# A change to a kernel

A Trainium2 kernel in Tile for eight cores. Each change is traced through the code before it is run; then its result is given, and at the end why.

## The inputs

From the reference program:

~~~python
kernel_name = 'mk_seq_postln_d1_jaxref_r4_942cfd'
~~~

The reference program's inputs, by name, type and shape, before any split over the cores:

~~~text
L0_attn_x: bfloat16 [4, 2048, 256]
L0_attn_sin: bfloat16 [1369, 16]
L0_attn_cos: bfloat16 [1369, 16]
L0_attn_w_qkv: bfloat16 [256, 768]
L0_attn_b_qkv: bfloat16 [768]
L0_attn_w_proj: bfloat16 [256, 256]
L0_attn_b_proj: bfloat16 [256]
L0_ffn_w_gate: bfloat16 [704, 256]
L0_ffn_w_up: bfloat16 [704, 256]
L0_ffn_w_down: bfloat16 [256, 704]
~~~

## The kernel

This version passes the check below.

~~~python
import concourse.bass as bass
import concourse.tile as tile
from concourse import mybir
from concourse.masks import make_identity
F32 = mybir.dt.float32
BF16 = mybir.dt.bfloat16
I32 = mybir.dt.int32
ALU = mybir.AluOpType
ACTF = mybir.ActivationFunctionType
AX = mybir.AxisListType
N_TOK, C, H, DH = 2048, 256, 16, 16
N_ROPE = 1369
PREFIX = N_TOK - N_ROPE
OWN = N_TOK // 2
INTER = 704
GROUP = [list(range(8))]
ALL = ("core_a", "core_b", "hbm")
def input_shard_spec():
    return {
        "L0_attn_x": (("core_a", "core_b"), None, None),
        "L0_ffn_w_gate": (ALL, None),
        "L0_ffn_w_up": (ALL, None),
        "L0_ffn_w_down": (ALL, None),
    }
def kernel(tc, ins, outs):
    nc = tc.nc
    x = ins["L0_attn_x"]
    cos, sin = ins["L0_attn_cos"], ins["L0_attn_sin"]
    w_qkv, b_qkv = ins["L0_attn_w_qkv"], ins["L0_attn_b_qkv"]
    w_proj, b_proj = ins["L0_attn_w_proj"], ins["L0_attn_b_proj"]
    w_gate, w_up, w_down = ins["L0_ffn_w_gate"], ins["L0_ffn_w_up"], ins["L0_ffn_w_down"]
    out = outs[0]
    V, S, G, T, SY = nc.vector, nc.scalar, nc.gpsimd, nc.tensor, nc.sync
    from contextlib import ExitStack
    with ExitStack() as es:
        pool = lambda **k: es.enter_context(tc.tile_pool(**k))
        cst = pool(name="cst", bufs=1)
        dram = pool(name="dram", bufs=1, space=bass.MemoryType.DRAM)
        wk = pool(name="wk", bufs=2)
        pP = pool(name="pP", bufs=14)
        psS = es.enter_context(tc.psum_pool(name="psS", bufs=3))
        psO = es.enter_context(tc.psum_pool(name="psO", bufs=1))
        psM = es.enter_context(tc.psum_pool(name="psM", bufs=1))
        pid = SY.partition_id()
        half = pid % 2
        vpid = V.partition_id()
        vhalf = vpid % 2
        csn = cst.tile([128, 2, 16, DH], BF16, name="csn")
        V.memset(csn[:, 0], 1.0)
        V.memset(csn[:, 1], 0.0)
        p0, j0 = PREFIX // 16, PREFIX % 16
        for i, src in ((0, cos), (1, sin)):
            S.dma_start(
                out=csn[p0 + 1 : 128, i],
                in_=src[16 - j0 : N_ROPE, :].rearrange("(p j) d -> p j d", j=16),
            )
            S.dma_start(out=csn[p0 : p0 + 1, i, j0:16, :], in_=src[0 : 16 - j0, :].unsqueeze(0))
        xn = cst.tile([128, 16, C], BF16, name="xn")
        xv = x[0, :, :].rearrange("(p j) c -> p j c", j=16)
        wqkv = cst.tile([128, 2, 3 * C], BF16, name="wqkv")
        wv_ = w_qkv[:, :].rearrange("(c p) n -> p c n", p=128)
        for q in range(4):
            hf = half if q < 2 else (1 - half)
            SY.dma_start(
                out=xn[:, q * 4 : q * 4 + 4, :],
                in_=xv[:, bass.ds(hf * 8 + (q % 2) * 4, 4), :],
            )
            if q == 0:
                S.dma_start(out=wqkv[:, :, 0 : 2 * C], in_=wv_[:, :, 0 : 2 * C])
        bqkv = cst.tile([1, 3 * C], BF16, name="bqkv")
        S.dma_start(out=bqkv[:], in_=b_qkv[:].unsqueeze(0))
        S.dma_start(out=wqkv[:, :, 2 * C : 3 * C], in_=wv_[:, :, 2 * C : 3 * C])
        bv_bc = cst.tile([128, C], BF16, name="bv_bc")
        SY.dma_start(out=bv_bc[:], in_=b_qkv[2 * C : 3 * C].partition_broadcast(128))
        bp_bc = cst.tile([128, C], BF16, name="bp_bc")
        SY.dma_start(out=bp_bc[:], in_=b_proj[:].partition_broadcast(128))
        wp = cst.tile([128, 2, C], BF16, name="wp")
        SY.dma_start(out=wp[:], in_=w_proj[:, :].rearrange("(c p) n -> p c n", p=128))
        wgu = cst.tile([88, 2, C], BF16, name="wgu")
        SY.dma_start(out=wgu[:, 0, :], in_=w_gate[:, :])
        SY.dma_start(out=wgu[:, 1, :], in_=w_up[:, :])
        wd = cst.tile([32, INTER], BF16, name="wd")
        SY.dma_start(out=wd[:], in_=w_down[:, :])
        es.enter_context(tc.manual_schedule(engines={
            mybir.EngineType.PE, mybir.EngineType.Activation, mybir.EngineType.DVE, mybir.EngineType.Pool}))
        ident = cst.tile([128, 128], BF16, name="ident")
        make_identity(nc, ident[:])
        identf = cst.tile([128, 128], F32, name="identf")
        one1 = cst.tile([1, 1], BF16, name="one1")
        G.memset(one1[:], 1.0)
        warm = cst.tile([1, 1], F32, name="warm")
        S.activation(warm[:], one1[:], ACTF.Exp)
        mhalf = cst.tile([128, 8], F32, name="mhalf")
        xT = [cst.tile([128, 2, 512], BF16, name=f"xT{i}") for i in range(4)]
        Tt = [cst.tile([128, 512], BF16, name=f"Tt{i}") for i in range(4)]
        KT = [[cst.tile([128, 512], BF16, name=f"KT{h}_{i}") for i in range(4)] for h in range(4)]
        QT = [[cst.tile([128, 512], BF16, name=f"QT{h}_{i}") for i in range(2)] for h in range(4)]
        vA = [cst.tile([128, 4, H, 32], BF16, name=f"vA{i}") for i in range(4)]
        tn = [cst.tile([128, 4, 4, 2, DH], BF16, name=f"tn{i}") for i in range(4)]
        bx = cst.tile([128, 8, C], F32, name="bx")
        bias_row = cst.tile([1, 2, H, 32], BF16, name="bias_row")
        wQK = [cst.tile([128, 2, H, 32], BF16, name=f"wqk{i}") for i in range(2)]
        bqk = cst.tile([128, 8], F32, name="bqk")
        def spread(eng, dst, src):
            eng.tensor_copy(dst[..., 0:16], src)
            eng.tensor_scalar(out=dst[..., 16:24], in0=src[..., 8:16], scalar1=-1.0, scalar2=0.0, op0=ALU.mult, op1=ALU.add)
            eng.tensor_copy(dst[..., 24:32], src[..., 0:8])
        for i in range(2):
            b_ = bqkv[:, i * C : (i + 1) * C].rearrange("p (h d) -> p h d", d=DH)
            d_ = bias_row[:, i]
            G.tensor_copy(d_[:, :, 0:16], b_)
            G.tensor_scalar(out=d_[:, :, 16:24], in0=b_[:, :, 8:16], scalar1=-1.0, scalar2=0.0, op0=ALU.mult, op1=ALU.add)
            G.tensor_copy(d_[:, :, 24:32], b_[:, :, 0:8])
        G.tensor_copy(identf[:], ident[:])
        G.memset(mhalf[:], -0.5)
        for k in range(4):
            G.memset(vA[k][:, :, :, 16:32], 0.0)
            G.memset(vA[k][:, :, :, 16:17], 1.0)
        def w_prep(i):
            for c in range(2):
                src = wqkv[:, c, i * C : (i + 1) * C].rearrange("p (h d) -> p h d", d=DH)
                d_ = wQK[i][:, c]
                V.tensor_copy(d_[:, :, 0:16], src)
                V.tensor_scalar(out=d_[:, :, 16:24], in0=src[:, :, 8:16], scalar1=-1.0, scalar2=None, op0=ALU.mult)
                V.tensor_copy(d_[:, :, 24:32], src[:, :, 0:8])
        dup = cst.tile([128, 4, 2, DH], BF16, name="dup")
        idv = ident[:].rearrange("p (g e d) -> p g e d", g=4, e=2)
        for e in range(2):
            V.tensor_tensor(out=dup[:, :, e, :], in0=idv[:, :, 0, :], in1=idv[:, :, 1, :], op=ALU.add)
        def psum(slot, shape, dt, name):
            if slot == "S":
                return psS.tile(shape, dt, name=name, tag="S")
            return psM.tile(shape, dt, name=name, tag="M")
        def tn_build(pc):
            hf = vhalf if pc < 2 else (1 - vhalf)
            for i in range(2):
                V.tensor_copy(
                    tn[pc][:, :, :, i, :],
                    csn[:, i, bass.ds(hf * 8 + (pc % 2) * 4, 4), :].unsqueeze(2).to_broadcast([128, 4, 4, DH]),
                )
        def do_T(pc, eng, slot="S"):
            ps = psum(slot, [128, 4, 128], BF16, "tps")
            for j in range(4):
                T.transpose(ps[:, j, :], tn[pc][:, j].rearrange("p g i d -> p (g i d)"), ident[:])
            f = S.copy if eng == "S" else V.tensor_copy
            f(Tt[pc][:], ps[:].rearrange("p j t -> p (j t)"))
        def do_xT(pc, eng, slot="S"):
            ps = psum(slot, [128, 2, 4, 128], BF16, "xps")
            for j in range(4):
                for c in range(2):
                    T.transpose(ps[:, c, j, :], xn[:, pc * 4 + j, c * 128 : c * 128 + 128], ident[:])
            f = S.copy if eng == "S" else V.tensor_copy
            f(xT[pc][:], ps[:].rearrange("p c j t -> p c (j t)"))
        def qk_mm(i, hg, pc, slot):
            ps = psum(slot, [128, 512], F32, "qkps")
            for c in range(2):
                T.matmul(
                    ps[:], lhsT=wQK[i][:, c, hg * 4 : hg * 4 + 4, :].rearrange("p h e -> p (h e)"),
                    rhs=xT[pc][:, c, :], start=(c == 0), stop=(c == 1),
                )
            return ps
        def do_K(hg, pc, slot="M"):
            ps = qk_mm(1, hg, pc, slot)
            V.scalar_tensor_tensor(
                out=KT[hg][pc][:], in0=ps[:], scalar=bqk[:, 4 + hg : 5 + hg], in1=Tt[pc][:], op0=ALU.add, op1=ALU.mult
            )
        def gen_Q(hg, pc, slot="M", eng="V"):
            yield ("M", 0.6)
            ps = qk_mm(0, hg, pc, slot)
            qq = wk.tile([128, 512], BF16, name="qq", tag="qq")
            V.scalar_tensor_tensor(
                out=qq[:], in0=ps[:], scalar=bqk[:, hg : hg + 1], in1=Tt[pc][:], op0=ALU.add, op1=ALU.mult
            )
            yield ("M", 0.6)
            ps2 = psum(slot, [128, 512], F32, "qdps")
            T.matmul(ps2[:], lhsT=dup[:].rearrange("p g e d -> p (g e d)"), rhs=qq[:], start=True, stop=True)
            (S.copy if eng == "S" else V.tensor_copy)(QT[hg][pc][:], ps2[:])
        def do_TX(pc):
            ps = psS.tile([128, 2, 1024], BF16, name="txps", tag="S")
            for j in range(4):
                T.transpose(ps[:, 0, j * 128 : j * 128 + 128], tn[pc][:, j].rearrange("p g i d -> p (g i d)"), ident[:])
            for j in range(4):
                for c in range(2):
                    o = (c * 4 + j) * 128
                    T.transpose(ps[:, 1, o : o + 128], xn[:, pc * 4 + j, c * 128 : c * 128 + 128], ident[:])
            V.tensor_copy(Tt[pc][:], ps[:, 0, 0:512])
            V.tensor_copy(xT[pc][:], ps[:, 1].rearrange("p (c t) -> p c t", c=2))
        def do_V4(pc):
            ps = psS.tile([128, 4, C], F32, name="vps", tag="S")
            for j in range(4):
                for c in range(2):
                    T.matmul(
                        ps[:, j], lhsT=xT[pc][:, c, j * 128 : j * 128 + 128],
                        rhs=wqkv[:, c, 2 * C : 3 * C], start=(c == 0), stop=(c == 1),
                    )
            V.tensor_tensor(
                out=vA[pc][:, :, :, 0:16], in0=ps[:].rearrange("p j (h d) -> p j h d", d=DH),
                in1=bv_bc[:].rearrange("p (h d) -> p h d", d=DH).unsqueeze(1).to_broadcast([128, 4, H, DH]), op=ALU.add,
            )
        us = lambda n: (70 + n) / 960.0
        def gen_quant(src, dst, P, nb, tg, half_scale=False):
            n = nb * 16
            yield ("D", us(n) + 0.4)
            am = wk.tile([P, nb], F32, name="am" + tg, tag="am" + tg)
            sc = wk.tile([P, nb], F32, name="sc" + tg, tag="sc" + tg)
            rc = wk.tile([P, nb], F32, name="rc" + tg, tag="rc" + tg)
            v = wk.tile([P, nb, 16], F32, name="v" + tg, tag="v" + tg)
            m = wk.tile([P, nb, 16], F32, name="m" + tg, tag="m" + tg)
            bc = lambda t: t[:].unsqueeze(2).to_broadcast([P, nb, 16])
            V.tensor_reduce(out=am[:], in_=src, axis=AX.X, op=ALU.max, apply_absolute_value=True)
            V.tensor_scalar(out=sc[:], in0=am[:], scalar1=(1.0 / 6.0) * (1 + 4e-7), scalar2=1e-12, op0=ALU.mult, op1=ALU.max)
            V.reciprocal(rc[:], sc[:])
            yield ("D", us(n) + us(n / 2))
            V.tensor_tensor(out=v[:], in0=src, in1=bc(rc), op=ALU.mult)
            V.tensor_scalar(out=m[:].bitcast(I32), in0=v[:].bitcast(I32), scalar1=0x7F800000, scalar2=None, op0=ALU.bitwise_and)
            yield ("D", us(n) + us(n / 2))
            V.tensor_scalar(out=m[:], in0=m[:], scalar1=1.0, scalar2=1.5 * 2.0**22, op0=ALU.max, op1=ALU.mult)
            V.tensor_tensor(out=v[:], in0=v[:], in1=m[:], op=ALU.add)
            yield ("D", 2 * us(n))
            V.tensor_tensor(out=v[:], in0=v[:], in1=m[:], op=ALU.subtract)
            if half_scale:
                V.tensor_scalar(out=sc[:], in0=sc[:], scalar1=0.5, scalar2=None, op0=ALU.mult)
            V.tensor_tensor(out=dst, in0=v[:], in1=bc(sc), op=ALU.mult)
        blk = lambda ap: ap.rearrange("p (b e) -> p b e", e=16)
        mine = cst.tile([128, 544], BF16, name="mine")
        every = cst.tile([128, 8, 544], BF16, name="every")
        DB = [(0, 128), (128, 256), (256, 352), (352, 480), (480, 608), (608, 704)]
        def gen_weights():
            gq = cst.tile([88, 2, C], BF16, name="gq")
            dq = cst.tile([32, INTER], BF16, name="dq")
            for i in range(2):
                yield from gen_quant(blk(wgu[:, i, :]), blk(gq[:, i, :]), 88, 16, "x", half_scale=(i == 1))
            yield from gen_quant(blk(wd[:]), blk(dq[:]), 32, 44, "h")
            yield ("M", 0.7)
            ps = psM.tile([128, 544], BF16, name="wps", tag="M")
            for i in range(2):
                for c in range(2):
                    T.transpose(ps[:, (i * 2 + c) * 88 : (i * 2 + c + 1) * 88], gq[:, i, c * 128 : c * 128 + 128], ident[0:88, 0:88])
            for c, (a, b) in enumerate(DB):
                T.transpose(ps[0 : b - a, 352 + c * 32 : 384 + c * 32], dq[:, a:b], ident[0:32, 0:32])
            V.memset(mine[96:128, :], 0.0)
            V.tensor_copy(mine[:, 0:352], ps[:, 0:352])
            for c, (a, b) in enumerate(DB):
                V.tensor_copy(mine[0 : b - a, 352 + c * 32 : 384 + c * 32], ps[0 : b - a, 352 + c * 32 : 384 + c * 32])
            with tc.collective(replica_groups=GROUP, shared_outs=[every[:]], sems=1) as cc:
                (recv,) = cc.sems
                cc.remote_dma_broadcast_einops(every[:], mine[:], remote_sem=recv, repeat="R p f -> S p R f")
                cc.wait_inc(recv, 16, acquire=[every[:]])
        CH = [(0, 256), (256, 256), (512, 256), (768, 128), (896, 128)]
        steps = []
        for ci, (q0, Q) in enumerate(CH):
            KS = 512 // Q
            for hg in range(4):
                for ktg in range(16 // KS):
                    for pr in range(2):
                        steps.append((ci, q0, Q, hg, ktg * KS, KS, pr))
        NP = len(steps) // 2
        oT = psO.tile([128, 2, 256], F32, name="oT", tag="O")
        sts, Ps, ops, onat = {}, {}, {}, {}
        def emit_S(i):
            if i >= len(steps):
                return
            ci, q0, Q, hg, kt0, KS, pr = steps[i]
            s = psS.tile([128, 2, 512], F32, name="sT", tag="S")
            qc = q0 % 512
            for k in range(KS):
                for gi in range(2):
                    r = 32 * (2 * pr + gi)
                    kt = kt0 + k
                    T.matmul(
                        s[:, gi, k * Q : (k + 1) * Q],
                        lhsT=KT[hg][kt // 4][r : r + 32, (kt % 4) * 128 : (kt % 4) * 128 + 128],
                        rhs=QT[hg][q0 // 512][r : r + 32, qc : qc + Q], start=True, stop=True,
                    )
            sts[i] = s
        def emit_E(i):
            p = pP.tile([128, 2, 512], BF16, name="pT", tag="P")
            S.activation(p[:], sts.pop(i)[:], ACTF.Exp, scale=0.25)
            Ps[i] = p
        def emit_PV(g):
            ci, q0, Q, hg, kt0, KS, _ = steps[2 * g]
            if kt0 == 0:
                ops[ci, hg] = oT[:, (ci * 4 + hg) % 2]
            o = ops[ci, hg]
            for k in range(KS):
                for pr in range(2):
                    p = Ps[2 * g + pr]
                    for gi in range(2):
                        h4 = 2 * pr + gi
                        kt = kt0 + k
                        T.matmul(
                            o[32 * h4 : 32 * h4 + 32, 0:Q], lhsT=vA[kt // 4][:, kt % 4, hg * 4 + h4, :],
                            rhs=p[:, gi, k * Q : (k + 1) * Q], start=(kt == 0), stop=(kt == 15),
                        )
            del Ps[2 * g], Ps[2 * g + 1]
            return kt0 + KS == 16
        def gen_finish_hg(ci, hg):
            q0, Q = CH[ci]
            nt = Q // 128
            o = ops.pop((ci, hg))
            if hg == 0:
                onat[ci] = wk.tile([128, nt, C], BF16, name="onat", tag="onat")
            yield ("D", us(Q))
            osb = wk.tile([128, Q], F32, name="osb", tag="osb")
            V.tensor_copy(osb[:], o[:, 0:Q])
            yield ("M", 0.5)
            ps = psM.tile([128, nt, 4, 32], F32, name="onps", tag="M")
            for t in range(nt):
                T.transpose(ps[:, t].rearrange("p g e -> p (g e)"), osb[:, t * 128 : t * 128 + 128], identf[:])
            rc = wk.tile([128, nt, 4], F32, name="rcl", tag="rcl")
            V.reciprocal(rc[:], ps[:, :, :, 16])
            V.tensor_tensor(
                out=onat[ci][:, :, hg * 64 : hg * 64 + 64].rearrange("p t (g d) -> p t g d", d=DH),
                in0=ps[:, :, :, 0:16], in1=rc[:].unsqueeze(3).to_broadcast([128, nt, 4, DH]), op=ALU.mult,
            )
        obs, left = {}, {}
        def gen_ln(src, dst, tg):
            yield ("D", us(256) + 0.3)
            st6 = wk.tile([128, 6], F32, name="st6" + tg, tag="st6" + tg)
            mv = wk.tile([128, 2], F32, name="mv" + tg, tag="mv" + tg)
            rs = wk.tile([128, 1], F32, name="rs" + tg, tag="rs" + tg)
            V.bn_stats(st6[:], src)
            V.bn_aggr(mv[:], st6[:])
            V.tensor_scalar(out=rs[:], in0=mv[:, 1:2], scalar1=1e-5, scalar2=None, op0=ALU.add)
            G.tensor_tensor(out=rs[:], in0=rs[:], in1=mhalf[:, 0:1], op=ALU.pow)
            yield ("D", us(256))
            V.tensor_scalar(out=dst, in0=src, scalar1=mv[:, 0:1], scalar2=rs[:], op0=ALU.subtract, op1=ALU.mult)
        def send_out(ci):
            q0, Q = CH[ci]
            nt, j = Q // 128, q0 // 128
            every_o = cst.tile([128, 8, nt, C], BF16, name="every_o", tag="every_o")
            with tc.collective(replica_groups=GROUP, shared_outs=[every_o[:]], sems=1) as cc:
                (recv,) = cc.sems
                cc.remote_dma_broadcast_einops(
                    every_o[:].rearrange("p r t c -> p r (t c)"), obs[ci][:].rearrange("p t c -> p (t c)"),
                    remote_sem=recv, repeat="R p f -> S p R f",
                )
                cc.wait_inc(recv, 16, acquire=[every_o[:]])
            dst = out[:, :, :].rearrange("b (p h j) c -> p b h j c", h=2, p=128)
            last = ci == len(CH) - 1
            for r in range(8):
                e = S if last and r % 2 else SY
                e.dma_start(out=dst[:, r // 2, r % 2, j : j + nt, :], in_=every_o[:, r])
        def gen_ffn(ci, t, later):
            q0, Q = CH[ci]
            nt, j = Q // 128, q0 // 128 + t
            if t == 0:
                obs[ci] = wk.tile([128, nt, C], BF16, name="ob", tag="ob")
                left[ci] = nt
            yield ("M", us(256))
            on = onat[ci]
            ps = psM.tile([128, 2, 128], BF16, name="otps", tag="M")
            for c in range(2):
                T.transpose(ps[:, c, :], on[:, t, c * 128 : c * 128 + 128], ident[:])
            oTb = wk.tile([128, 2, 128], BF16, name="oTb", tag="oTb")
            V.tensor_copy(oTb[:], ps[:])
            yield ("M", us(256))
            yp = psM.tile([128, C], F32, name="yp", tag="M")
            for c in range(2):
                T.matmul(yp[:], lhsT=oTb[:, c, :], rhs=wp[:, c, :], start=(c == 0), stop=(c == 1))
            y = wk.tile([128, C], F32, name="y", tag="y")
            V.tensor_tensor(out=y[:], in0=yp[:], in1=bx[:, j, :], op=ALU.add)
            x1 = wk.tile([128, C], F32, name="x1", tag="x1")
            yield from gen_ln(y[:], x1[:], "a")
            xq = wk.tile([128, C], BF16, name="xq", tag="xq")
            yield from gen_quant(blk(x1[:]), blk(xq[:]), 128, 16, "x")
            yield ("M", us(256))
            ps = psM.tile([128, 2, 128], BF16, name="xqps", tag="M")
            for c in range(2):
                T.transpose(ps[:, c, :], xq[:, c * 128 : c * 128 + 128], ident[:])
            xqT = wk.tile([128, 2, 128], BF16, name="xqT", tag="xqT")
            V.tensor_copy(xqT[:], ps[:])
            h = wk.tile([128, INTER], F32, name="h", tag="h")
            for s in range(2):
                yield ("G", 2 * us(352))
                gu = psS.tile([128, 2, 512], F32, name="gu", tag="S")
                for i in range(2):
                    for c in range(2):
                        o = (i * 2 + c) * 88
                        T.matmul(
                            gu[:, i, 0:352], lhsT=xqT[:, c, :], rhs=every[:, 4 * s : 4 * s + 4, o : o + 88],
                            start=(c == 0), stop=(c == 1),
                        )
                def fin(gu=gu, s=s):
                    th = wk.tile([128, 352], F32, name="th", tag="th")
                    S.activation(th[:], gu[:, 0, 0:352], ACTF.Tanh, scale=0.5)
                    V.scalar_tensor_tensor(
                        out=th[:], in0=th[:], scalar=1.0, in1=gu[:, 0, 0:352], op0=ALU.add, op1=ALU.mult
                    )
                    V.tensor_tensor(out=h[:, s * 352 : s * 352 + 352], in0=th[:], in1=gu[:, 1, 0:352], op=ALU.mult)
                later(fin)
            yield ("W", 0)
            hq = wk.tile([128, INTER], BF16, name="hq", tag="hq")
            yield from gen_quant(blk(h[:]), blk(hq[:]), 128, 44, "h")
            yield ("M", us(704))
            ps = psM.tile([128, 6, 128], BF16, name="hqps", tag="M")
            for c, (a, b) in enumerate(DB):
                T.transpose(ps[0 : b - a, c, :], hq[:, a:b], ident[:])
            hqT = wk.tile([128, 6, 128], BF16, name="hqT", tag="hqT")
            for c in (0, 3):
                V.tensor_copy(hqT[:, c : c + 2, :], ps[:, c : c + 2, :])
                V.tensor_copy(hqT[0:96, c + 2, :], ps[0:96, c + 2, :])
            yield ("M", us(256))
            y2 = psM.tile([128, C], F32, name="y2", tag="M")
            for c, (a, b) in enumerate(DB):
                T.matmul(
                    y2[:].rearrange("p (r n) -> p r n", r=8), lhsT=hqT[0 : b - a, c, :],
                    rhs=every[0 : b - a, :, 352 + c * 32 : 384 + c * 32], start=(c == 0), stop=(c == 5),
                )
            z = wk.tile([128, C], F32, name="z", tag="z")
            V.tensor_tensor(out=z[:], in0=y2[:], in1=x1[:], op=ALU.add)
            yield from gen_ln(z[:], obs[ci][:, t], "b")
            left[ci] -= 1
            if left[ci] == 0:
                send_out(ci)
        class Bg:
            def __init__(self, make):
                self.wait = 0
                self.gen = make(self)
                self.step()
            def step(self):
                self.next = next(self.gen, None)
            def run(self):
                while self.next:
                    self.step()
        tn_build(0)
        w_prep(1)
        w_prep(0)
        do_T(0, "S")
        do_xT(0, "V")
        bps = psM.tile([128, 8], F32, name="bps", tag="M")
        for i in range(2):
            for hg in range(4):
                T.matmul(
                    bps[:, i * 4 + hg : i * 4 + hg + 1],
                    lhsT=bias_row[:, i, hg * 4 : hg * 4 + 4, :].rearrange("p h e -> p (h e)"),
                    rhs=one1[:], start=True, stop=True,
                )
        V.tensor_copy(bqk[:], bps[:])
        gq0 = Bg(lambda b: gen_Q(0, 0, "S", "S"))
        gq0.step()
        do_K(0, 0, "S")
        gq0.run()
        emit_S(0)
        tn_build(1)
        do_TX(1)
        emit_S(1)
        emit_S(2)
        do_K(0, 1, "M")
        early = {0: [lambda: tn_build(2), lambda: do_TX(2), lambda: do_K(0, 2)],
                 1: [lambda: tn_build(3), lambda: do_TX(3), lambda: do_K(0, 3)],
                 2: [lambda: do_V4(0)], 4: [lambda: do_V4(1)], 6: [lambda: do_V4(2)], 8: [lambda: do_V4(3)]}
        def gen_K(hg):
            for pc in range(4):
                yield ("M", us(512))
                do_K(hg, pc)
        def gen_misc():
            yield ("D", 0)
            for j in range(8):
                G.tensor_tensor(out=bx[:, j, :], in0=xn[:, j, :], in1=bp_bc[:], op=ALU.add)
        from collections import deque
        gperiod = 0
        todo_T = deque()
        def later_for(b):
            def later(fn):
                b.wait += 1
                def f():
                    fn()
                    b.wait -= 1
                todo_T.append((gperiod + 2, f))
            return later
        bg = deque()
        for hg in range(1, 4):
            bg.append(lambda b, hg=hg: gen_Q(hg, 0))
            bg.append(lambda b, hg=hg: gen_K(hg))
        bg.append(lambda b: gen_misc())
        bg.append(lambda b: gen_weights())
        for hg in range(4):
            bg.append(lambda b, hg=hg: gen_Q(hg, 1))
        pri, act = [], []
        def on_pv(g):
            ci, q0, Q, hg, _, _, _ = steps[2 * g]
            pri.append(Bg(lambda b: gen_finish_hg(ci, hg)))
            if hg == 3:
                for t in range(Q // 128):
                    bg.append((lambda b, t=t: gen_ffn(ci, t, later_for(b)), pri[-1]))
        LAG = 4
        pv_next = 0
        credit = 0.0
        def background(g, mmax):
            nonlocal credit
            while len(act) < 2 and bg:
                e = bg[0]
                if isinstance(e, tuple):
                    if e[1].next:
                        break
                    e = e[0]
                bg.popleft()
                act.append(Bg(e))
            m_used = g_used = 0
            for b in list(pri) + list(act):
                while b.next:
                    kind, cost = b.next
                    if kind == "W":
                        if b.wait:
                            break
                        b.step()
                        continue
                    if credit <= 0:
                        break
                    if kind == "M":
                        if m_used >= mmax:
                            break
                        m_used += 1
                    elif kind == "G":
                        if g_used or g + 2 >= NP:
                            break
                        g_used += 1
                    credit -= cost
                    b.step()
            pri[:] = [b for b in pri if b.next]
            act[:] = [b for b in act if b.next]
        for g in range(NP):
            gperiod = g
            emit_E(2 * g)
            while todo_T and todo_T[0][0] <= g:
                todo_T.popleft()[1]()
            emit_E(2 * g + 1)
            emit_S(2 * g + 3)
            emit_S(2 * g + 4)
            lag = LAG if g < NP - 12 else max(1, LAG - (g - (NP - 12)) // 3)
            while pv_next <= g - lag:
                if emit_PV(pv_next):
                    on_pv(pv_next)
                pv_next += 1
            for fn in early.pop(g, []):
                fn()
            if g >= 1:
                credit = min(credit + 1.45, 2.0)
                background(g, 2 if g < 8 else 1)
        while pv_next < NP:
            if emit_PV(pv_next):
                on_pv(pv_next)
            pv_next += 1
        while todo_T:
            todo_T.popleft()[1]()
        while pri or act or bg:
            credit = 100.0
            gperiod = 0
            background(-10, 3)
            while todo_T:
                todo_T.popleft()[1]()
~~~

## The check

Each version is built for the chip and then run in the instruction-level simulator with its race detector on. The run must end, and the outputs must be finite and agree with the reference within bounds. A version can fail by a data race, a semaphore race, a deadlock, NaN or inf, wrong values, a read of memory that it has not written, or a refusal by the build. The simulator fills memory that was never written with NaN and refuses most reads of bytes that still belong to an earlier tile. Tile gives a tile its slot at its first write; tiles of one tag take their slots in the order in which the code first writes them, while other ready work may be reordered; a deadlock over slots is found when the kernel is built.

## Change 1, to the kernel above

~~~diff
--- before.py
+++ after.py
@@ -197,7 +197,7 @@
                 out=vA[pc][:, :, :, 0:16], in0=ps[:].rearrange("p j (h d) -> p j h d", d=DH),
                 in1=bv_bc[:].rearrange("p (h d) -> p h d", d=DH).unsqueeze(1).to_broadcast([128, 4, H, DH]), op=ALU.add,
             )
-        us = lambda n: (70 + n) / 960.0
+        us = lambda n: (70 + n) / 960.0 + 0.13
         def gen_quant(src, dst, P, nb, tg, half_scale=False):
             n = nb * 16
             yield ("D", us(n) + 0.4)
@@ -247,13 +247,14 @@
                 cc.remote_dma_broadcast_einops(every[:], mine[:], remote_sem=recv, repeat="R p f -> S p R f")
                 cc.wait_inc(recv, 16, acquire=[every[:]])
         CH = [(0, 256), (256, 256), (512, 256), (768, 128), (896, 128)]
+        order = [(ci, hg) for hg in range(4) for ci in (0, 1)] + [(ci, hg) for ci in (2, 3, 4) for hg in range(4)]
         steps = []
-        for ci, (q0, Q) in enumerate(CH):
+        for n, (ci, hg) in enumerate(order):
+            q0, Q = CH[ci]
             KS = 512 // Q
-            for hg in range(4):
-                for ktg in range(16 // KS):
-                    for pr in range(2):
-                        steps.append((ci, q0, Q, hg, ktg * KS, KS, pr))
+            for ktg in range(16 // KS):
+                for pr in range(2):
+                    steps.append((ci, q0, Q, hg, ktg * KS, KS, pr))
         NP = len(steps) // 2
         oT = psO.tile([128, 2, 256], F32, name="oT", tag="O")
         sts, Ps, ops, onat = {}, {}, {}, {}
@@ -261,6 +262,9 @@
             if i >= len(steps):
                 return
             ci, q0, Q, hg, kt0, KS, pr = steps[i]
+            for b in act + list(bg):
+                if isinstance(b, Bg) and b.key in ((hg, "K"), (hg, "Q", q0 // 512)):
+                    b.run()
             s = psS.tile([128, 2, 512], F32, name="sT", tag="S")
             qc = q0 % 512
             for k in range(KS):
@@ -280,7 +284,7 @@
         def emit_PV(g):
             ci, q0, Q, hg, kt0, KS, _ = steps[2 * g]
             if kt0 == 0:
-                ops[ci, hg] = oT[:, (ci * 4 + hg) % 2]
+                ops[ci, hg] = oT[:, order.index((ci, hg)) % 2]
             o = ops[ci, hg]
             for k in range(KS):
                 for pr in range(2):
@@ -299,7 +303,7 @@
             nt = Q // 128
             o = ops.pop((ci, hg))
             if hg == 0:
-                onat[ci] = wk.tile([128, nt, C], BF16, name="onat", tag="onat")
+                onat[ci] = wk.tile([128, nt, C], BF16, name="onat", tag="onat", bufs=4)
             yield ("D", us(Q))
             osb = wk.tile([128, Q], F32, name="osb", tag="osb")
             V.tensor_copy(osb[:], o[:, 0:Q])
@@ -323,12 +327,13 @@
             V.bn_aggr(mv[:], st6[:])
             V.tensor_scalar(out=rs[:], in0=mv[:, 1:2], scalar1=1e-5, scalar2=None, op0=ALU.add)
             G.tensor_tensor(out=rs[:], in0=rs[:], in1=mhalf[:, 0:1], op=ALU.pow)
+            yield ("L", 0.9)
             yield ("D", us(256))
             V.tensor_scalar(out=dst, in0=src, scalar1=mv[:, 0:1], scalar2=rs[:], op0=ALU.subtract, op1=ALU.mult)
         def send_out(ci):
             q0, Q = CH[ci]
             nt, j = Q // 128, q0 // 128
-            every_o = cst.tile([128, 8, nt, C], BF16, name="every_o", tag="every_o")
+            every_o = wk.tile([128, 8, nt, C], BF16, name="every_o", tag="every_o")
             with tc.collective(replica_groups=GROUP, shared_outs=[every_o[:]], sems=1) as cc:
                 (recv,) = cc.sems
                 cc.remote_dma_broadcast_einops(
@@ -345,7 +350,7 @@
             q0, Q = CH[ci]
             nt, j = Q // 128, q0 // 128 + t
             if t == 0:
-                obs[ci] = wk.tile([128, nt, C], BF16, name="ob", tag="ob")
+                obs[ci] = wk.tile([128, nt, C], BF16, name="ob", tag="ob", bufs=3)
                 left[ci] = nt
             yield ("M", us(256))
             on = onat[ci]
@@ -384,10 +389,12 @@
                 def fin(gu=gu, s=s):
                     th = wk.tile([128, 352], F32, name="th", tag="th")
                     S.activation(th[:], gu[:, 0, 0:352], ACTF.Tanh, scale=0.5)
-                    V.scalar_tensor_tensor(
-                        out=th[:], in0=th[:], scalar=1.0, in1=gu[:, 0, 0:352], op0=ALU.add, op1=ALU.mult
-                    )
-                    V.tensor_tensor(out=h[:, s * 352 : s * 352 + 352], in0=th[:], in1=gu[:, 1, 0:352], op=ALU.mult)
+                    def rest():
+                        V.scalar_tensor_tensor(
+                            out=th[:], in0=th[:], scalar=1.0, in1=gu[:, 0, 0:352], op0=ALU.add, op1=ALU.mult
+                        )
+                        V.tensor_tensor(out=h[:, s * 352 : s * 352 + 352], in0=th[:], in1=gu[:, 1, 0:352], op=ALU.mult)
+                    return rest
                 later(fin)
             yield ("W", 0)
             hq = wk.tile([128, INTER], BF16, name="hq", tag="hq")
@@ -413,9 +420,14 @@
             left[ci] -= 1
             if left[ci] == 0:
                 send_out(ci)
+        from collections import deque
+        bg = deque()
+        pri, act = [], []
         class Bg:
-            def __init__(self, make):
+            def __init__(self, make, key=None):
+                self.key = key
                 self.wait = 0
+                self.ready = 0.0
                 self.gen = make(self)
                 self.step()
             def step(self):
@@ -447,9 +459,11 @@
         emit_S(1)
         emit_S(2)
         do_K(0, 1, "M")
-        early = {0: [lambda: tn_build(2), lambda: do_TX(2), lambda: do_K(0, 2)],
-                 1: [lambda: tn_build(3), lambda: do_TX(3), lambda: do_K(0, 3)],
-                 2: [lambda: do_V4(0)], 4: [lambda: do_V4(1)], 6: [lambda: do_V4(2)], 8: [lambda: do_V4(3)]}
+        early = {
+            0: [(1.8, lambda: (tn_build(2), do_TX(2)))], 1: [(0.75, lambda: do_K(0, 2))],
+            2: [(1.8, lambda: (tn_build(3), do_TX(3)))], 3: [(0.75, lambda: do_K(0, 3)), (1.2, lambda: do_V4(0))],
+            5: [(1.2, lambda: do_V4(1))], 7: [(1.2, lambda: do_V4(2))], 9: [(1.2, lambda: do_V4(3))],
+        }
         def gen_K(hg):
             for pc in range(4):
                 yield ("M", us(512))
@@ -458,26 +472,27 @@
             yield ("D", 0)
             for j in range(8):
                 G.tensor_tensor(out=bx[:, j, :], in0=xn[:, j, :], in1=bp_bc[:], op=ALU.add)
-        from collections import deque
         gperiod = 0
         todo_T = deque()
         def later_for(b):
             def later(fn):
                 b.wait += 1
                 def f():
-                    fn()
-                    b.wait -= 1
+                    rest = fn()
+                    def r():
+                        rest()
+                        b.ready = clk["dve"] + 0.15
+                        b.wait -= 1
+                    return r
                 todo_T.append((gperiod + 2, f))
             return later
-        bg = deque()
         for hg in range(1, 4):
-            bg.append(lambda b, hg=hg: gen_Q(hg, 0))
-            bg.append(lambda b, hg=hg: gen_K(hg))
+            bg.append(Bg(lambda b, hg=hg: gen_Q(hg, 0), (hg, "Q", 0)))
+            bg.append(Bg(lambda b, hg=hg: gen_K(hg), (hg, "K")))
         bg.append(lambda b: gen_misc())
         bg.append(lambda b: gen_weights())
         for hg in range(4):
-            bg.append(lambda b, hg=hg: gen_Q(hg, 1))
-        pri, act = [], []
+            bg.append(Bg(lambda b, hg=hg: gen_Q(hg, 1), (hg, "Q", 1)))
         def on_pv(g):
             ci, q0, Q, hg, _, _, _ = steps[2 * g]
             pri.append(Bg(lambda b: gen_finish_hg(ci, hg)))
@@ -486,9 +501,11 @@
                     bg.append((lambda b, t=t: gen_ffn(ci, t, later_for(b)), pri[-1]))
         LAG = 4
         pv_next = 0
-        credit = 0.0
-        def background(g, mmax):
-            nonlocal credit
+        clk = {"act": 0.0, "dve": 0.0, "m": 0.0}
+        def spend(b, cost, at):
+            clk["dve"] = max(clk["dve"], at) + cost
+            b.ready = clk["dve"] + 0.15
+        def background(g, mmax, now, end, lim):
             while len(act) < 2 and bg:
                 e = bg[0]
                 if isinstance(e, tuple):
@@ -496,7 +513,7 @@
                         break
                     e = e[0]
                 bg.popleft()
-                act.append(Bg(e))
+                act.append(e if isinstance(e, Bg) else Bg(e))
             m_used = g_used = 0
             for b in list(pri) + list(act):
                 while b.next:
@@ -506,26 +523,38 @@
                             break
                         b.step()
                         continue
-                    if credit <= 0:
+                    if kind == "L":
+                        b.ready += cost
+                        b.step()
+                        continue
+                    at = end if kind in "MG" else max(clk["dve"], now)
+                    if b.ready > at or max(clk["dve"], at) + cost > lim:
                         break
                     if kind == "M":
-                        if m_used >= mmax:
+                        if m_used >= mmax or clk["m"] > at:
                             break
                         m_used += 1
+                        spend(b, cost, at + 0.3)
+                        clk["m"] = b.ready
                     elif kind == "G":
                         if g_used or g + 2 >= NP:
                             break
                         g_used += 1
-                    credit -= cost
+                    else:
+                        spend(b, cost, at)
                     b.step()
             pri[:] = [b for b in pri if b.next]
             act[:] = [b for b in act if b.next]
         for g in range(NP):
             gperiod = g
+            now = clk["act"]
             emit_E(2 * g)
+            fins = []
             while todo_T and todo_T[0][0] <= g:
-                todo_T.popleft()[1]()
+                fins.append(todo_T.popleft()[1]())
+                clk["act"] += 0.344
             emit_E(2 * g + 1)
+            end = clk["act"] = clk["act"] + 1.81
             emit_S(2 * g + 3)
             emit_S(2 * g + 4)
             lag = LAG if g < NP - 12 else max(1, LAG - (g - (NP - 12)) // 3)
@@ -533,20 +562,27 @@
                 if emit_PV(pv_next):
                     on_pv(pv_next)
                 pv_next += 1
-            for fn in early.pop(g, []):
+            for cost, fn in early.pop(g, []):
                 fn()
-            if g >= 1:
-                credit = min(credit + 1.45, 2.0)
-                background(g, 2 if g < 8 else 1)
+                clk["dve"] = max(clk["dve"], end) + cost
+            background(g, 2 if g < 8 else 1, now, end, now + 1.5 if fins else end + 1.5)
+            for fn in fins:
+                clk["dve"] = max(clk["dve"], now + 1.5) + 2 * us(352)
+                fn()
         while pv_next < NP:
             if emit_PV(pv_next):
                 on_pv(pv_next)
             pv_next += 1
         while todo_T:
-            todo_T.popleft()[1]()
+            todo_T.popleft()[1]()()
         while pri or act or bg:
-            credit = 100.0
             gperiod = 0
-            background(-10, 3)
+            for b in pri + act:
+                b.ready = 0
+            clk = {"act": 0.0, "dve": 0.0, "m": 0.0}
+            background(-10, 3, 0.0, 0.0, 1e9)
+            fins = []
             while todo_T:
-                todo_T.popleft()[1]()
+                fins.append(todo_T.popleft()[1]())
+            for fn in fins:
+                fn()
~~~

### Trace

1. Hunks in order.
 - `us` gains 0.13; it only feeds scheduling costs.
 - `steps` follows `order`: hg-major over ci 0 and 1, then ci 2, 3, 4.
 - `emit_S` force-runs keyed background items (writers of KT, QT; psM, `qq`).
 - The `oT` half comes from `order.index`.
 - `onat` gets bufs=4, `ob` bufs=3; `every_o` moves to `wk` (bufs=2).
 - `gen_ln` gains an "L" yield.
 - `fin` is split: Tanh first, then `rest` (th, gu, h).
 - `bg`, `act`, `pri`, `deque` are defined earlier; `Bg` gains `key` and `ready`.
 - `early` is respread over g = 0..9.
 - A clock replaces credit, in the main loop and the drain.

2. Names. `emit_S(0)` evaluates `act + list(bg)`; both are bound just before `class Bg`, and `Bg` exists before that call. `Bg(...)` at append time runs each generator to its first yield; `gen_Q` and `gen_K` issue nothing before it. `clk = {...}` in the drain rebinds a variable of `kernel`, whose cell `spend` and `r` share. `todo_T.popleft()[1]()()` calls f, then r. All resolve.

3. Is KT written before emit_S reads it? For ci 0, KS=2, so kt 4 is at step 4, kt 8 at step 8, kt 12 at step 12. Step 8 is emitted at g=2 (2g+4); `do_K(0, 2)` is in early[1], after `do_TX(2)` in early[0]. Step 12 is emitted at g=4; `do_K(0, 3)` is in early[3], after TX(3) in early[2]. Each writer precedes its reader.

4. vA. PV(g) is emitted at period g+4. kt 0 needs vA[0] at period 4 (V4(0) at 3); kt 4 is PV(2), period 6 (V4(1) at 5); kt 8 is PV(4), period 8 (V4 at 7); kt 12 is PV(6), period 10 (V4 at 9). One period of margin each.

5. Could gen_K(1) reach pc 3 before TX(3), now that background also runs at g=0? At g=0, end=1.81 and dve=1.81+1.8=3.61, above lim 3.31: nothing is issued. At g=1, dve=4.37 after the early K; gen_Q costs 0.6 to 4.97 against lim 5.12; gen_K costs 0.736 and is refused. TX(3) comes at g=2, before that background call. Safe.

6. Later heads. hg 1 starts at unit 2, g=16, first emitted at g=14 (step 32). The loop over `act + list(bg)` runs keys (1,"K") and (1,"Q",0) to completion there. For ci 2, q0//512 = 1 matches `(hg, "Q", 1)`. Items already run stay in bg with next None and drop out of act. KT[0] and QT[0][0] are written directly. Every QT and KT read has an earlier writer.

7. oT halves: `order.index % 2` alternates by unit. A new unit's start=True clears bits over the whole bank, but the other half's group has already stopped. Can the osb copy be emitted after the half is reused? The next unit lasts 8 periods, or 4 for Q=128, about 3 with the shrinking lag. In an ordinary period dve is at most about now+1.5, so 0.47 fits under now+3.31. A fin period may refuse it, but "G" is refused in fin periods, so at most two of those are consecutive. The copy keeps its place.

8. Does delaying `rest` to the period's end lock psS (3 slots)? Let gu be allocated at period g after S(2g+4); its fin is at g+2. In period g+2 PE issues S(2g+7), S(2g+8), PV, while V runs background before `rest`. M steps there would wait on PE work behind those S tiles. For M, at=end is at least now+2.15 while lim is now+1.5, so M and G are never issued in a fin period. Only D remains.

9. One D does depend on that period's PE work: gen_finish's `V.tensor_copy(osb[:], o[:, 0:Q])` may follow PV emitted in the same period, hence behind S(2g+8). So rest waits osb, osb waits PV, PV waits S(2g+8). Does S(2g+8) need gu's slot? Held: gu, S(2g+5), S(2g+6). E(2g+5) frees one for S(2g+7); E(2g+6), first on ACT in g+3, frees one for S(2g+8). Slots come from a free pool at first write, so gu's slot is not required. P tiles: groups g-2..g+3 are 12 of 14, so E(2g+6) has room.

10. The harder case: gu1 at g, gu2 at g+1. In g+2, S(2g+7) takes E(2g+6)'s slot; S(2g+8) takes E(2g+7)'s. ACT in g+3 runs E(2g+6), Tanh2, E(2g+7). Tanh2 needs gu2 (matmuls ahead of S(2g+7) on PE) and a second `th` buffer, which bufs=2 gives. E(2g+7) needs S(2g+7), done. No cycle under pool allocation; a strict three-slot rotation would be different, which leaves some risk.

11. `every` must be written before ffn's G. Keyed K and Q for hg 1..3 total 18 M steps, about one per period, ending near g=25; gen_weights has 12 D steps and one M, so it ends near g=45. ffn of ci 0 follows unit 6, g about 59. Weights come first.

12. `rest` still precedes the reading of h: `b.wait -= 1` happens only in r, and "W" breaks until it is zero. W is reached only after both G steps. `gu` and `s` are parameters of fin, and h belongs to each generator. th and gu stay live through `rest`, as recorded accesses.

13. Buffers. onat[4] is the fifth of four slots, near g=115; onat[0]'s readers start near g=59, and are earlier on the queues. At most two ffn items are active, matching x1, h, xq bufs=2. every_o alternates two slots; each collective names it in shared_outs and acquires it, and all cores trace one program, so addresses agree.

14. Space in bytes: cst about 103,360; pP 28,672; wk pairs 44,992; onat 4,096; ob 3,072; every_o 16,384: about 200,576. The Trainium skill's SBUF page gives about 208 KiB usable, 212,992. It fits by about 12 KB. PSUM stays 6+1+1 banks.

15. Drain: ready is zeroed for pri and act each pass and clk is reset, so each pass issues at least one step; G is limited to one per call and its fin is completed afterwards. With g=-10 the `g + 2 >= NP` test is false. It terminates.

16. Weighing: no missing writer, no half reused early, no illegal operand. The riskiest access is gu held until the late `rest` against S(2g+8); it closes on `emit_E` at the head of the next period freeing another S slot, with M and G barred by `now + 1.5 if fins`. The residual risk is a slot deadlock at build. The forecast is that the check is passed.

Verdict before the run: it passes the check (chance of passing: 77 in 100).

### Result

The version passed the check.

## Why change 1 passed

A near version read memory that it had not written, or went out of bounds:

~~~text
concourse.bass_interp.WorkerFailure: Worker process crashed during simulation: 1 (exit code 1), 2 (exit code 1), 3 (exit code 1), 4 (exit code 1), 5 (exit code 1), 6 (exit code 1), 7 (exit code 1), 8 (exit code 1)
Worker 1 raised RuntimeError: Attempt to read data for sbuf tensor KT1_0_171 (id: 32) accessed memory that's uninitialized
(The other workers' errors are in this exception's `raised`, and on stderr.)
~~~

From that version to this one (the hunks that bear on the fault; 5 others are left out):

~~~diff
--- before.py
+++ after.py
@@ -248,11 +248,12 @@
                 cc.wait_inc(recv, 16, acquire=[every[:]])
         CH = [(0, 256), (256, 256), (512, 256), (768, 128), (896, 128)]
+        order = [(ci, hg) for hg in range(4) for ci in (0, 1)] + [(ci, hg) for ci in (2, 3, 4) for hg in range(4)]
         steps = []
-        for ci, (q0, Q) in enumerate(CH):
+        for n, (ci, hg) in enumerate(order):
+            q0, Q = CH[ci]
             KS = 512 // Q
-            for hg in range(4):
-                for ktg in range(16 // KS):
-                    for pr in range(2):
-                        steps.append((ci, q0, Q, hg, ktg * KS, KS, pr))
+            for ktg in range(16 // KS):
+                for pr in range(2):
+                    steps.append((ci, q0, Q, hg, ktg * KS, KS, pr))
         NP = len(steps) // 2
         oT = psO.tile([128, 2, 256], F32, name="oT", tag="O")
@@ -262,4 +263,7 @@
                 return
             ci, q0, Q, hg, kt0, KS, pr = steps[i]
+            for b in act + list(bg):
+                if isinstance(b, Bg) and b.key in ((hg, "K"), (hg, "Q", q0 // 512)):
+                    b.run()
             s = psS.tile([128, 2, 512], F32, name="sT", tag="S")
             qc = q0 % 512
@@ -417,6 +421,10 @@
             if left[ci] == 0:
                 send_out(ci)
+        from collections import deque
+        bg = deque()
+        pri, act = [], []
         class Bg:
-            def __init__(self, make):
+            def __init__(self, make, key=None):
+                self.key = key
                 self.wait = 0
                 self.ready = 0.0
@@ -480,13 +487,11 @@
                 todo_T.append((gperiod + 2, f))
             return later
-        bg = deque()
         for hg in range(1, 4):
-            bg.append(lambda b, hg=hg: gen_Q(hg, 0))
-            bg.append(lambda b, hg=hg: gen_K(hg))
+            bg.append(Bg(lambda b, hg=hg: gen_Q(hg, 0), (hg, "Q", 0)))
+            bg.append(Bg(lambda b, hg=hg: gen_K(hg), (hg, "K")))
         bg.append(lambda b: gen_misc())
         bg.append(lambda b: gen_weights())
         for hg in range(4):
-            bg.append(lambda b, hg=hg: gen_Q(hg, 1))
-        pri, act = [], []
+            bg.append(Bg(lambda b, hg=hg: gen_Q(hg, 1), (hg, "Q", 1)))
         def on_pv(g):
             ci, q0, Q, hg, _, _, _ = steps[2 * g]
@@ -509,5 +514,5 @@
                     e = e[0]
                 bg.popleft()
-                act.append(Bg(e))
+                act.append(e if isinstance(e, Bg) else Bg(e))
             m_used = g_used = 0
             for b in list(pri) + list(act):
~~~

The easiest place to break is the first use of a head group: `emit_S` reads `KT[hg][kt // 4]` and `QT[hg][q0 // 512]`, and for hg 1 to 3 only background items write them.

In the near version `steps` ran ci-major, so hg 1 began at step 16, issued by `emit_S(2 * g + 4)` at g=6. Its items were unkeyed and issued only when the clock in `background` allowed, so nothing forced `gen_K(1)` ahead of that matmul. The message names `KT1_0`, read uninitialized; its first reader in the code is step 16's matmul, with `KT[1][0]` as lhsT.

Here `order` delays hg 1 to step 32 (g=14), when the clock has already let out the last step of `gen_K(1)` (at g=12); and, whatever the clock allows, `emit_S` runs every item keyed `(hg, "K")` or `(hg, "Q", q0 // 512)` to its end before the matmul. Hence the `Bg` objects with keys in `bg`.

The rule is the check's, seen in the message: a matmul may not read memory that has not been written, so under Tile the write must come before it in the code's order. Tile orders only accesses already traced. The original kernel had no guard either; its credit of 1.45 a period, with up to two M steps while g < 8, got the first three steps, at about 0.6 each, out in time.

On a chip. No chip run of this version is shown, and a pass in the simulator leaves that open.

The trace in hindsight. The forecast was right. Step 6 decided it: step 32 at g=14, with completion by key as the guard; the near version's message confirms that this was the live danger. Step 16 instead ranked `gu` held until the late `rest` as the riskiest access, a different risk that the run also clears.

One detail of step 6 is false: by the clock `gen_Q(1, 0)` ends at g=4 and `gen_K(1)` at g=12, so at g=14 the loop finds nothing of hg 1 left to run; its conclusion, that every read has an earlier writer, stands. Step 13's "near g=115" is the group whose PV ends the unit; the period is 119. Recounted and correct: 4.97 against 5.12 and the refused K step (step 5), 18 M steps (11), 200,576 bytes (14).

Step 11's "near g=25" and "near g=45" are estimates. Steps 9 and 10 rest on slots coming from a free pool, with step 10 leaving strict rotation open; the build found no slot deadlock, which settles that doubt for this program.

To carry over. When a change re-times background work that writes tiles, find the first read of each tile and check that some line forces its writer to be issued earlier, rather than a cost budget that merely tends to.
